# A change to a kernel

A Trainium2 kernel in raw Bass for eight cores. Each change is traced through the code before it is run; then its result is given, and at the end why.

## The inputs

From the reference program:

~~~python
kernel_name = 'mk_conv_preact_d1_conv_nchw64_92bac9'
_drawn_inputs = setup_inputs
def setup_inputs(seed: int = 0):
    np.random.seed(seed)
    _w = jnp.asarray
    def _rec_inputs():
        import jax
        import jax.numpy as jnp
        _gk = jax.random.key(seed)
        x = -0.000125 + 0.9999 * jax.random.normal(jax.random.fold_in(_gk, 1), (8, 64, 256, 256), jnp.float32)
        return x
    x = _rec_inputs()
    def _L0_conv_setup():
        import jax, jax.numpy as jnp
        import numpy as np
        P = 4
        key = jax.random.key(seed)
        k = jax.random.split(key, 6)
        B, C, H, W, HID = (8, 64, 256, 256, 256)
        return {'x': jax.random.normal(k[0], (B, C, H, W), dtype=jnp.float32), 'w1': jax.random.normal(k[1], (HID, C), dtype=jnp.float32) * 0.05, 'b1': jax.random.normal(k[2], (HID,), dtype=jnp.float32) * 0.05, 'w2': jax.random.normal(k[3], (C, HID), dtype=jnp.float32) * 0.05, 'b2': jax.random.normal(k[4], (C,), dtype=jnp.float32) * 0.05, 'cweight': jax.random.normal(k[5], (P, P // 2 + 1, C, 2), dtype=jnp.float32)}
    _L0_conv_all = _L0_conv_setup()
    _L0_conv_in = {k: v for k, v in _L0_conv_all.items() if k in ('w1', 'b1', 'w2', 'b2', 'cweight', )}
    del _L0_conv_all
    return {
        "x": x,
        "L0_conv_w1": _L0_conv_in["w1"],
        "L0_conv_b1": _L0_conv_in["b1"],
        "L0_conv_w2": _L0_conv_in["w2"],
        "L0_conv_b2": _L0_conv_in["b2"],
        "L0_conv_cweight": _L0_conv_in["cweight"],
    }
def setup_inputs(seed=0):
    import zlib
    import numpy as np
    out = dict(_drawn_inputs(seed))
    spreads = {}
    factors = {}
    for name, (base, spread) in spreads.items():
        noise = np.random.default_rng([zlib.crc32(name.encode()), seed]).standard_normal(out[name].shape)
        drawn = base * np.exp(spread * noise) if base else spread * noise
        out[name] = jnp.asarray(drawn.astype(out[name].dtype))
    for name, factor in factors.items():
        out[name] = (out[name] * factor).astype(out[name].dtype)
    return out
~~~

## The kernel

This version passes the check below.

~~~python
from contextlib import ExitStack
import numpy as np
import concourse.bass as bass
from concourse import mybir
F32 = mybir.dt.float32
F32R = mybir.dt.float32r
ALU = mybir.AluOpType
ACT = mybir.ActivationFunctionType
B, C, H, W, HID = 8, 64, 256, 256, 256
CORES = B
PATCH = 4
POS = PATCH * PATCH
EPS = 1e-5
P = 128
KH = HID // P
NI = 2
CW = 512
CHUNKS = H // PATCH
SQ = 32
BLK = CW // SQ
CH, CL = C // SQ, SQ
BATCH = 8
BATCHES = CHUNKS // BATCH
N = BATCH * BLK
GROUP = CW // N
GROUPS = CL // GROUP
PAIRS = GROUPS // 2
STAT = 6
FREQS = PATCH * (PATCH // 2 + 1) * 2 * 2
SEL = NI * CH * 2
FILTER_LOADS = 4
WEIGHT_LOADS = 4
LOADS = [(c, 4) for c in range(0, CHUNKS - 4, 4)] + [(c, 2) for c in range(CHUNKS - 4, CHUNKS, 2)]
WARM = 16
RING = 3
IN_FLIGHT = 4
def filter_tables():
    alpha = np.zeros((CH, FREQS, NI, CH, POS, 2))
    beta = np.zeros((CH, FREQS, POS))
    r, s = np.divmod(np.arange(POS), PATCH)
    f = 0
    for u in range(PATCH):
        for v in range(PATCH // 2 + 1):
            angle = 2 * np.pi * (u * r + v * s) / PATCH
            k = (2 if v == 1 else 1) / POS
            cos, sin = np.round(np.cos(angle)), np.round(np.sin(angle))
            for one, two in ((cos, cos), (sin, sin), (-cos, sin), (sin, cos)):
                for ch in range(CH):
                    alpha[ch, f, :, ch] = k * one[None, :, None]
                    beta[ch, f] = two
                f += 1
    return alpha.reshape(CH * FREQS, P), beta.reshape(CH * FREQS, POS)
def selections():
    i, ch, _, p = np.indices((NI, CH, POS, 2)).reshape(4, P)
    return np.stack([(i == a) & (ch == b) & (p == c)
                     for a in range(NI) for b in range(CH) for c in range(2)], axis=1)
def program(nc, x, xo, w1t, b1t, w2t, b2t, cwt, alphas, betas, sels, out):
    ctx = ExitStack()
    with ctx:
        def sb(name, shape, dt=F32):
            return ctx.enter_context(nc.sbuf_tensor(name, shape, dt))
        def ps(name, shape):
            return ctx.enter_context(nc.psum_tensor(name, shape, F32))
        def sem(name):
            return ctx.enter_context(nc.semaphore(name))
        image = sb("image", [P, CHUNKS, CW])
        xhi = sb("xhi", [P, RING, CW], F32R)
        xlo = sb("xlo", [P, RING, CW], F32R)
        hid = sb("hid", [P, 2, KH, NI, CW])
        ysb = sb("ysb", [P, 2, CW])
        sums = sb("sums", [P, PAIRS, 2, CW])
        wconv = sb("wconv", [P, CL, P])
        w1 = sb("w1", [P, HID])
        w1scaled = sb("w1scaled", [P, HID])
        w1hi = sb("w1hi", [P, HID], F32R)
        w1lo = sb("w1lo", [P, HID], F32R)
        w2 = sb("w2", [P, KH, C])
        b1 = sb("b1", [P, KH])
        b2 = sb("b2", [P, 1])
        cw = sb("cw", [CH * FREQS, CL])
        alpha = sb("alpha", [CH * FREQS, P])
        beta = sb("beta", [CH * FREQS, POS])
        scaled = sb("scaled", [CH * FREQS, CL, POS])
        sel = sb("sel", [P, SEL])
        stats = sb("stats", [P, CHUNKS, STAT])
        mv = sb("mv", [P, 2])
        other = sb("other", [P, 2])
        joined = sb("joined", [P, 2])
        group = sb("group", [P, 2])
        dist = sb("dist", [P, 1])
        nmean = sb("nmean", [P, 1])
        var = sb("var", [P, 1])
        rstd = sb("rstd", [P, 1])
        nhalf = sb("nhalf", [P, 1])
        spare = sb("spare", [P, 1])
        hps = ps("hps", [P, KH, NI, CW])
        yps = ps("yps", [P, 2, CW])
        zps = ps("zps", [P, 2, CW])
        filter_in = sem("filter_in")
        weights_in = sem("weights_in")
        x_in = [sem(f"x_in{n}") for n in range(IN_FLIGHT)]
        xo_in = [sem(f"xo_in{n}") for n in range(PAIRS)]
        x_out = [sem(f"x_out{n}") for n in range(PAIRS)]
        scaled_ready = sem("scaled_ready")
        taps_ready = sem("taps_ready")
        wconv_ready = sem("wconv_ready")
        nmean_ready = sem("nmean_ready")
        var_ready = sem("var_ready")
        rstd_ready = sem("rstd_ready")
        nhalf_ready = sem("nhalf_ready")
        w1_scaled = sem("w1_scaled")
        w1_cut = sem("w1_cut")
        hi_ready = sem("hi_ready")
        staged = sem("staged")
        mm1_done = sem("mm1_done")
        gelu_done = sem("gelu_done")
        mm2_done = sem("mm2_done")
        ycopied = sem("ycopied")
        transposed = sem("transposed")
        z_ready = sem("z_ready")
        z_added = sem("z_added")
        def turned(c):
            return image[:, c].rearrange("p (l b) -> p b l", b=BLK)
        def channel(b, l):
            return image[:, b * BATCH:(b + 1) * BATCH, l * BLK:(l + 1) * BLK]
        block = ctx.enter_context(nc.Block())
        @block.sync
        def _(sp):
            def load(piece):
                first, chunks = LOADS[piece]
                of = slice(first, first + chunks)
                sp.dma_start(image[:, of], x[:, of]).then_inc(x_in[piece % IN_FLIGHT], 16)
            def load_sums(n):
                sp.dma_start(sums[:, n % PAIRS], xo[:, n]).then_inc(xo_in[n % PAIRS], 16)
            for piece in range(IN_FLIGHT):
                load(piece)
            for piece in range(IN_FLIGHT, len(LOADS)):
                sp.wait_ge(x_in[piece % IN_FLIGHT], 16 * (piece // IN_FLIGHT))
                load(piece)
            for n in range(PAIRS):
                load_sums(n)
            pairs = BATCHES * PAIRS
            for n in range(pairs):
                sp.wait_ge(z_added, 2 * n + 2)
                sp.dma_start(out[:, n], sums[:, n % PAIRS]).then_inc(x_out[n % PAIRS], 16)
                before = n - 1
                if 0 <= before < pairs - PAIRS:
                    sp.wait_ge(x_out[before % PAIRS], 16 * (before // PAIRS + 1))
                    load_sums(before + PAIRS)
            for k in range(PAIRS):
                sp.wait_ge(x_out[k], 16 * BATCHES)
        @block.gpsimd
        def _(pool):
            pool.wait_ge(filter_in, 16 * FILTER_LOADS)
            nc.gpsimd.tensor_tensor(scaled[:], cw[:].unsqueeze(2).broadcast_to([CH * FREQS, CL, POS]),
                                    beta[:].unsqueeze(1).broadcast_to([CH * FREQS, CL, POS]),
                                    ALU.mult).then_inc(scaled_ready, 1)
            pool.wait_ge(nhalf_ready, 1)
            pool.wait_ge(var_ready, 1)
            nc.gpsimd.tensor_tensor(rstd[:], var[:], nhalf[:], ALU.pow).then_inc(rstd_ready, 1)
            pool.wait_ge(w1_scaled, 1)
            nc.gpsimd.tensor_tensor(w1lo[:], w1scaled[:], w1hi[:].bitcast(F32), ALU.subtract).then_inc(w1_cut, 1)
        @block.scalar
        def _(act):
            def gelu(c, k):
                act.wait_ge(mm1_done, KH * c + k + 1)
                nc.scalar.activation(hid[:, c % 2, k], hps[:, k], ACT.Gelu,
                                     bias=b1[:, k:k + 1]).then_inc(gelu_done, 1)
            def copy_y(c):
                act.wait_ge(mm2_done, c + 1)
                if c >= 2:
                    act.wait_ge(transposed, c - 1)
                nc.scalar.activation(ysb[:, c % 2], yps[:, c % 2], ACT.Identity,
                                     bias=b2[:, 0:1]).then_inc(ycopied, 1)
            for dst, src in ((cw, cwt), (beta, betas), (alpha, alphas), (sel, sels)):
                act.dma_start(dst[:], src).then_inc(filter_in, 16)
            for dst, src in ((w1, w1t), (w2, w2t), (b1, b1t), (b2, b2t)):
                act.dma_start(dst[:], src).then_inc(weights_in, 16)
            act.wait_ge(nhalf_ready, 1)
            nc.scalar.activation(spare[:], nhalf[:], ACT.Gelu)
            act.wait_ge(filter_in, 16 * FILTER_LOADS)
            act.wait_ge(taps_ready, 1)
            taps = zps[:, 0].rearrange("p (l o) -> p l o", o=POS)
            places = wconv[:].rearrange("p l (a o q) -> p a q l o", a=NI * CH, o=POS)
            for n in range(SEL):
                last = nc.scalar.activation(places[:, n // 2, n % 2], taps, ACT.Copy, scale=sel[:, n:n + 1])
            last.then_inc(wconv_ready, 1)
            act.wait_ge(weights_in, 16 * WEIGHT_LOADS)
            act.wait_ge(rstd_ready, 1)
            nc.scalar.activation(w1hi[:], w1[:], ACT.Copy, scale=rstd[:, 0:1])
            nc.scalar.activation(w1scaled[:], w1[:], ACT.Copy, scale=rstd[:, 0:1]).then_inc(w1_scaled, 1)
            for k in range(KH):
                gelu(0, k)
            for c in range(CHUNKS):
                if c + 1 < CHUNKS:
                    for k in range(KH):
                        gelu(c + 1, k)
                copy_y(c)
        @block.vector
        def _(dve):
            V = nc.vector
            def moments():
                def join(out, one, two, scale):
                    V.tensor_scalar(dist[:], one[:, 0:1], two[:, 0:1], scale, ALU.subtract, ALU.mult)
                    V.tensor_tensor(out[:], one[:], two[:], ALU.add)
                    dve.drain()
                    V.scalar_tensor_tensor(out[:, 1:2], dist[:], dist[:], out[:, 1:2], ALU.mult, ALU.add)
                    dve.drain()
                dve.drain()
                V.bn_aggr(mv[:], stats[:].rearrange("p u s -> p (u s)"))
                dve.drain()
                V.tensor_copy(other[0:C], mv[C:P])
                V.tensor_copy(other[C:P], mv[0:C])
                dve.drain()
                join(joined, mv, other, 0.5 ** 0.5)
                V.stream_shuffle(other[:], joined[:], [m ^ 1 for m in range(32)])
                dve.drain()
                join(group, joined, other, 0.5)
                V.tensor_scalar(var[:], group[:, 1:2], 0.25, EPS, ALU.mult, ALU.add).then_inc(var_ready, 1)
                V.tensor_scalar(nmean[:], group[:, 0:1], -0.25, None, ALU.mult).then_inc(nmean_ready, 1)
            def stage(c):
                if c == 0:
                    dve.wait_ge(nmean_ready, 1)
                if c >= RING:
                    dve.wait_ge(mm1_done, KH * (c - RING + 1))
                V.tensor_scalar(xhi[:, c % RING], image[:, c], nmean[:], None, ALU.add).then_inc(hi_ready, 1)
                dve.wait_ge(hi_ready, c + 1)
                V.scalar_tensor_tensor(xlo[:, c % RING], image[:, c], nmean[:], xhi[:, c % RING].bitcast(F32),
                                       ALU.add, ALU.subtract).then_inc(staged, 1)
            def transpose(c):
                dve.wait_ge(ycopied, c + 1)
                V.transpose(turned(c), ysb[:, c % 2]).then_inc(transposed, 1)
            def add_x(n):
                dve.wait_ge(z_ready, n + 1)
                if n % 2 == 0:
                    dve.wait_ge(xo_in[n // 2 % PAIRS], 16 * (n // 2 // PAIRS + 1))
                part = sums[:, n // 2 % PAIRS, n % 2]
                V.tensor_tensor(part, zps[:, n % 2], part, ALU.add).then_inc(z_added, 1)
            V.memset(nhalf[:], -0.5).then_inc(nhalf_ready, 1)
            for piece, (first, chunks) in enumerate(LOADS):
                dve.wait_ge(x_in[piece % IN_FLIGHT], 16 * (piece // IN_FLIGHT + 1))
                for c in range(first, first + chunks):
                    V.bn_stats(stats[:, c], image[:, c])
            moments()
            for c in range(RING):
                stage(c)
            for c in range(CHUNKS):
                if c > BATCH:
                    add_x(c - BATCH - 1)
                if c + RING < CHUNKS:
                    stage(c + RING)
                transpose(c)
            for n in range(CHUNKS - BATCH - 1, CHUNKS):
                add_x(n)
        @block.tensor
        def _(pe):
            T = nc.tensor
            def mm1(c, k):
                if k == 0:
                    pe.wait_ge(staged, c + 1)
                if c:
                    pe.wait_ge(gelu_done, KH * (c - 1) + k + 1)
                terms = ((w1hi, xhi), (w1hi, xlo), (w1lo, xhi))
                for t, (w, v) in enumerate(terms):
                    for i in range(NI):
                        rows = slice(i * C, (i + 1) * C)
                        last = T.matmul(hps[:, k, i], w[rows, k * P:(k + 1) * P], v[rows, c % RING],
                                        start=t == 0, stop=t == len(terms) - 1)
                last.then_inc(mm1_done, 1)
            def mm2(c, k):
                pe.wait_ge(gelu_done, KH * c + k + 1)
                if c >= 2 and k == 0:
                    pe.wait_ge(ycopied, c - 1)
                for i in range(NI):
                    last = T.matmul(yps[i * C:(i + 1) * C, c % 2], w2[:, k], hid[:, c % 2, k, i],
                                    start=k == 0, stop=k == KH - 1)
                if k == KH - 1:
                    last.then_inc(mm2_done, 1)
            def convolve(n):
                b, g = divmod(n, GROUPS)
                if g == 0:
                    pe.wait_ge(transposed, BATCH * (b + 1))
                if n >= 2:
                    pe.wait_ge(z_added, n - 1)
                for j in range(GROUP):
                    last = T.matmul(zps[:, n % 2, j * N:(j + 1) * N], wconv[:, g * GROUP + j],
                                    channel(b, g * GROUP + j), start=True, stop=True)
                last.then_inc(z_ready, 1)
            pe.wait_ge(filter_in, 16 * FILTER_LOADS)
            pe.wait_ge(scaled_ready, 1)
            T.matmul(zps[:, 0], alpha[:], scaled[:].rearrange("p l o -> p (l o)"),
                     start=True, stop=True).then_inc(taps_ready, 1)
            pe.wait_ge(wconv_ready, 1)
            last_load = len(LOADS) - 1
            pe.wait_ge(x_in[last_load % IN_FLIGHT], 16 * (last_load // IN_FLIGHT + 1))
            for _ in range(WARM):
                T.matmul(hps[:, 0, 0, 0:P], wconv[:, 0], wconv[:, 1], start=True, stop=True)
            pe.wait_ge(weights_in, 16 * WEIGHT_LOADS)
            pe.wait_ge(w1_cut, 1)
            for k in range(KH):
                mm1(0, k)
            for c in range(CHUNKS):
                if c + 1 < CHUNKS:
                    for k in range(KH):
                        mm1(c + 1, k)
                for k in range(KH):
                    mm2(c, k)
                if c >= BATCH:
                    convolve(c - BATCH)
            for n in range(CHUNKS - BATCH, CHUNKS):
                convolve(n)
def kernel(x, L0_conv_w1, L0_conv_b1, L0_conv_w2, L0_conv_b2, L0_conv_cweight):
    import concourse.bacc as bacc
    from concourse.bass_utils import run_bass_kernel_spmd
    w1t = np.asarray(L0_conv_w1).T
    alphas, betas = filter_tables()
    by_freq = np.asarray(L0_conv_cweight).reshape(PATCH, PATCH // 2 + 1, CH, CL, 2).transpose(2, 0, 1, 4, 3)
    shared = {
        "w1t": np.concatenate([w1t] * NI),
        "b1t": np.asarray(L0_conv_b1).reshape(KH, P).T,
        "w2t": np.asarray(L0_conv_w2).T.reshape(KH, P, C).transpose(1, 0, 2),
        "b2t": np.concatenate([np.asarray(L0_conv_b2)] * NI)[:, None],
        "cwt": np.repeat(by_freq.reshape(CH * FREQS // 2, CL), 2, axis=0),
        "alphas": alphas.astype(np.float32),
        "betas": betas.astype(np.float32),
        "sels": selections().astype(np.float32),
    }
    shared = {name: np.ascontiguousarray(a) for name, a in shared.items()}
    tiled = np.asarray(x).reshape(B, CH, CL, BATCHES, BATCH, PATCH, NI, BLK, 2, PATCH)
    placed = tiled.transpose(0, 6, 1, 2, 3, 4, 7, 5, 9, 8).reshape(B, P, CHUNKS, CW)
    onto = tiled.transpose(0, 6, 1, 5, 9, 8, 3, 2, 4, 7).reshape(B, P, BATCHES * PAIRS, 2, CW)
    maps = [{"x": np.ascontiguousarray(placed[b]), "xo": np.ascontiguousarray(onto[b]), **shared} for b in range(B)]
    nc = bacc.Bacc("TRN2", target_bir_lowering=False, num_devices=CORES)
    args = [nc.dram_tensor(name, a.shape, mybir.dt.from_np(a.dtype), kind="ExternalInput").ap()
            for name, a in maps[0].items()]
    out = nc.dram_tensor("out", (P, BATCHES * PAIRS, 2, CW), F32, kind="ExternalOutput").ap()
    program(nc, *args, out)
    result = run_bass_kernel_spmd(nc, maps, core_ids=list(range(CORES)))
    sums = np.stack([core["out"] for core in result.results])
    sums = sums.reshape(B, NI, CH, PATCH, PATCH, 2, BATCHES, CL, BATCH, BLK)
    return np.ascontiguousarray(sums.transpose(0, 2, 7, 6, 8, 3, 1, 9, 5, 4)).reshape(B, C, H, W)
~~~

## The check

Each version is built for the chip and then run in the instruction-level simulator with its race detector on. The run must end, and the outputs must be finite and agree with the reference within bounds. A version can fail by a data race, a semaphore race, a deadlock, NaN or inf, wrong values, a read of memory that it has not written, or a refusal by the build. The simulator fills memory that was never written with NaN and refuses most reads of bytes that still belong to an earlier tile.

## Change 1, to the kernel above

~~~diff
--- before.py
+++ after.py
@@ -22,12 +22,16 @@
 BATCH = 8
 BATCHES = CHUNKS // BATCH
 N = BATCH * BLK
-GROUP = CW // N
+GROUP = 2 * CW // N
 GROUPS = CL // GROUP
-PAIRS = GROUPS // 2
+HALVES = 2
+EVERY = BATCH // GROUPS
+SUMS = 4
+FIRST_LAST = (BATCHES - 1) * GROUPS
+BANKS = 8
 STAT = 6
 FREQS = PATCH * (PATCH // 2 + 1) * 2 * 2
-SEL = NI * CH * 2
+SEL = CH * 2
 FILTER_LOADS = 4
 WEIGHT_LOADS = 4
 LOADS = [(c, 4) for c in range(0, CHUNKS - 4, 4)] + [(c, 2) for c in range(CHUNKS - 4, CHUNKS, 2)]
@@ -51,9 +55,8 @@
                 f += 1
     return alpha.reshape(CH * FREQS, P), beta.reshape(CH * FREQS, POS)
 def selections():
-    i, ch, _, p = np.indices((NI, CH, POS, 2)).reshape(4, P)
-    return np.stack([(i == a) & (ch == b) & (p == c)
-                     for a in range(NI) for b in range(CH) for c in range(2)], axis=1)
+    _, ch, _, p = np.indices((NI, CH, POS, 2)).reshape(4, P)
+    return np.stack([(ch == a) & (p == b) for a in range(CH) for b in range(2)], axis=1)
 def program(nc, x, xo, w1t, b1t, w2t, b2t, cwt, alphas, betas, sels, out):
     ctx = ExitStack()
     with ctx:
@@ -68,8 +71,8 @@
         xlo = sb("xlo", [P, RING, CW], F32R)
         hid = sb("hid", [P, 2, KH, NI, CW])
         ysb = sb("ysb", [P, 2, CW])
-        sums = sb("sums", [P, PAIRS, 2, CW])
-        wconv = sb("wconv", [P, CL, P])
+        sums = sb("sums", [P, SUMS, NI, CW])
+        wconv = sb("wconv", [P, CL, C])
         w1 = sb("w1", [P, HID])
         w1scaled = sb("w1scaled", [P, HID])
         w1hi = sb("w1hi", [P, HID], F32R)
@@ -95,12 +98,12 @@
         spare = sb("spare", [P, 1])
         hps = ps("hps", [P, KH, NI, CW])
         yps = ps("yps", [P, 2, CW])
-        zps = ps("zps", [P, 2, CW])
+        zps = ps("zps", [P, NI, CW])
         filter_in = sem("filter_in")
         weights_in = sem("weights_in")
         x_in = [sem(f"x_in{n}") for n in range(IN_FLIGHT)]
-        xo_in = [sem(f"xo_in{n}") for n in range(PAIRS)]
-        x_out = [sem(f"x_out{n}") for n in range(PAIRS)]
+        xo_in = [sem(f"xo_in{n}") for n in range(SUMS)]
+        x_out = [sem(f"x_out{n}") for n in range(SUMS)]
         scaled_ready = sem("scaled_ready")
         taps_ready = sem("taps_ready")
         wconv_ready = sem("wconv_ready")
@@ -121,8 +124,10 @@
         z_added = sem("z_added")
         def turned(c):
             return image[:, c].rearrange("p (l b) -> p b l", b=BLK)
-        def channel(b, l):
-            return image[:, b * BATCH:(b + 1) * BATCH, l * BLK:(l + 1) * BLK]
+        def channel(b, l, i):
+            return image[i * C:(i + 1) * C, b * BATCH:(b + 1) * BATCH, l * BLK:(l + 1) * BLK]
+        def z_of(n):
+            return (zps[:], hps[:, 0], hps[:, 1], yps[:])[max(n - FIRST_LAST, 0) % (BANKS // NI)]
         block = ctx.enter_context(nc.Block())
         @block.sync
         def _(sp):
@@ -131,24 +136,24 @@
                 of = slice(first, first + chunks)
                 sp.dma_start(image[:, of], x[:, of]).then_inc(x_in[piece % IN_FLIGHT], 16)
             def load_sums(n):
-                sp.dma_start(sums[:, n % PAIRS], xo[:, n]).then_inc(xo_in[n % PAIRS], 16)
+                sp.dma_start(sums[:, n % SUMS], xo[:, n]).then_inc(xo_in[n % SUMS], 16)
             for piece in range(IN_FLIGHT):
                 load(piece)
             for piece in range(IN_FLIGHT, len(LOADS)):
                 sp.wait_ge(x_in[piece % IN_FLIGHT], 16 * (piece // IN_FLIGHT))
                 load(piece)
-            for n in range(PAIRS):
+            for n in range(SUMS):
                 load_sums(n)
-            pairs = BATCHES * PAIRS
-            for n in range(pairs):
-                sp.wait_ge(z_added, 2 * n + 2)
-                sp.dma_start(out[:, n], sums[:, n % PAIRS]).then_inc(x_out[n % PAIRS], 16)
+            groups = BATCHES * GROUPS
+            for n in range(groups):
+                sp.wait_ge(z_added, n + 1)
+                sp.dma_start(out[:, n], sums[:, n % SUMS]).then_inc(x_out[n % SUMS], 16)
                 before = n - 1
-                if 0 <= before < pairs - PAIRS:
-                    sp.wait_ge(x_out[before % PAIRS], 16 * (before // PAIRS + 1))
-                    load_sums(before + PAIRS)
-            for k in range(PAIRS):
-                sp.wait_ge(x_out[k], 16 * BATCHES)
+                if 0 <= before < groups - SUMS:
+                    sp.wait_ge(x_out[before % SUMS], 16 * (before // SUMS + 1))
+                    load_sums(before + SUMS)
+            for k in range(SUMS):
+                sp.wait_ge(x_out[k], 16 * (groups // SUMS))
         @block.gpsimd
         def _(pool):
             pool.wait_ge(filter_in, 16 * FILTER_LOADS)
@@ -181,7 +186,7 @@
             act.wait_ge(filter_in, 16 * FILTER_LOADS)
             act.wait_ge(taps_ready, 1)
             taps = zps[:, 0].rearrange("p (l o) -> p l o", o=POS)
-            places = wconv[:].rearrange("p l (a o q) -> p a q l o", a=NI * CH, o=POS)
+            places = wconv[:].rearrange("p l (a o q) -> p a q l o", a=CH, o=POS)
             for n in range(SEL):
                 last = nc.scalar.activation(places[:, n // 2, n % 2], taps, ACT.Copy, scale=sel[:, n:n + 1])
             last.then_inc(wconv_ready, 1)
@@ -232,10 +237,9 @@
                 V.transpose(turned(c), ysb[:, c % 2]).then_inc(transposed, 1)
             def add_x(n):
                 dve.wait_ge(z_ready, n + 1)
-                if n % 2 == 0:
-                    dve.wait_ge(xo_in[n // 2 % PAIRS], 16 * (n // 2 // PAIRS + 1))
-                part = sums[:, n // 2 % PAIRS, n % 2]
-                V.tensor_tensor(part, zps[:, n % 2], part, ALU.add).then_inc(z_added, 1)
+                dve.wait_ge(xo_in[n % SUMS], 16 * (n // SUMS + 1))
+                part = sums[:, n % SUMS]
+                V.tensor_tensor(part, z_of(n), part, ALU.add).then_inc(z_added, 1)
             V.memset(nhalf[:], -0.5).then_inc(nhalf_ready, 1)
             for piece, (first, chunks) in enumerate(LOADS):
                 dve.wait_ge(x_in[piece % IN_FLIGHT], 16 * (piece // IN_FLIGHT + 1))
@@ -245,12 +249,12 @@
             for c in range(RING):
                 stage(c)
             for c in range(CHUNKS):
-                if c > BATCH:
-                    add_x(c - BATCH - 1)
+                if c > BATCH and c % EVERY == 0:
+                    add_x((c - BATCH) // EVERY - 1)
                 if c + RING < CHUNKS:
                     stage(c + RING)
                 transpose(c)
-            for n in range(CHUNKS - BATCH - 1, CHUNKS):
+            for n in range(FIRST_LAST - 1, BATCHES * GROUPS):
                 add_x(n)
         @block.tensor
         def _(pe):
@@ -280,11 +284,17 @@
                 b, g = divmod(n, GROUPS)
                 if g == 0:
                     pe.wait_ge(transposed, BATCH * (b + 1))
-                if n >= 2:
-                    pe.wait_ge(z_added, n - 1)
+                if 1 <= n <= FIRST_LAST:
+                    pe.wait_ge(z_added, n)
+                elif n >= FIRST_LAST + BANKS // NI:
+                    pe.wait_ge(z_added, n - BANKS // NI + 1)
+                z = z_of(n)
                 for j in range(GROUP):
-                    last = T.matmul(zps[:, n % 2, j * N:(j + 1) * N], wconv[:, g * GROUP + j],
-                                    channel(b, g * GROUP + j), start=True, stop=True)
+                    m, h = divmod(j, HALVES)
+                    for i in range(NI):
+                        l = g * GROUP + j
+                        last = T.matmul(z[h * C:(h + 1) * C, i, m * N:(m + 1) * N],
+                                        wconv[i * C:(i + 1) * C, l], channel(b, l, i), start=True, stop=True)
                 last.then_inc(z_ready, 1)
             pe.wait_ge(filter_in, 16 * FILTER_LOADS)
             pe.wait_ge(scaled_ready, 1)
@@ -294,7 +304,7 @@
             last_load = len(LOADS) - 1
             pe.wait_ge(x_in[last_load % IN_FLIGHT], 16 * (last_load // IN_FLIGHT + 1))
             for _ in range(WARM):
-                T.matmul(hps[:, 0, 0, 0:P], wconv[:, 0], wconv[:, 1], start=True, stop=True)
+                T.matmul(hps[0:C, 0, 0, 0:P], wconv[:, 0], wconv[:, 1:3].rearrange("p l c -> p (l c)"), start=True, stop=True)
             pe.wait_ge(weights_in, 16 * WEIGHT_LOADS)
             pe.wait_ge(w1_cut, 1)
             for k in range(KH):
@@ -305,9 +315,10 @@
                         mm1(c + 1, k)
                 for k in range(KH):
                     mm2(c, k)
-                if c >= BATCH:
-                    convolve(c - BATCH)
-            for n in range(CHUNKS - BATCH, CHUNKS):
+                if c >= BATCH and c % EVERY == EVERY - 1:
+                    convolve((c - BATCH) // EVERY)
+            pe.wait_ge(ycopied, CHUNKS)
+            for n in range(FIRST_LAST, BATCHES * GROUPS):
                 convolve(n)
 def kernel(x, L0_conv_w1, L0_conv_b1, L0_conv_w2, L0_conv_b2, L0_conv_cweight):
     import concourse.bacc as bacc
@@ -328,14 +339,15 @@
     shared = {name: np.ascontiguousarray(a) for name, a in shared.items()}
     tiled = np.asarray(x).reshape(B, CH, CL, BATCHES, BATCH, PATCH, NI, BLK, 2, PATCH)
     placed = tiled.transpose(0, 6, 1, 2, 3, 4, 7, 5, 9, 8).reshape(B, P, CHUNKS, CW)
-    onto = tiled.transpose(0, 6, 1, 5, 9, 8, 3, 2, 4, 7).reshape(B, P, BATCHES * PAIRS, 2, CW)
+    turned = np.asarray(x).reshape(B, CH, GROUPS, GROUP // HALVES, HALVES, BATCHES, BATCH, PATCH, NI, BLK, 2, PATCH)
+    onto = turned.transpose(0, 4, 1, 7, 11, 10, 5, 2, 8, 3, 6, 9).reshape(B, P, BATCHES * GROUPS, NI, CW)
     maps = [{"x": np.ascontiguousarray(placed[b]), "xo": np.ascontiguousarray(onto[b]), **shared} for b in range(B)]
     nc = bacc.Bacc("TRN2", target_bir_lowering=False, num_devices=CORES)
     args = [nc.dram_tensor(name, a.shape, mybir.dt.from_np(a.dtype), kind="ExternalInput").ap()
             for name, a in maps[0].items()]
-    out = nc.dram_tensor("out", (P, BATCHES * PAIRS, 2, CW), F32, kind="ExternalOutput").ap()
+    out = nc.dram_tensor("out", (P, BATCHES * GROUPS, NI, CW), F32, kind="ExternalOutput").ap()
     program(nc, *args, out)
     result = run_bass_kernel_spmd(nc, maps, core_ids=list(range(CORES)))
     sums = np.stack([core["out"] for core in result.results])
-    sums = sums.reshape(B, NI, CH, PATCH, PATCH, 2, BATCHES, CL, BATCH, BLK)
-    return np.ascontiguousarray(sums.transpose(0, 2, 7, 6, 8, 3, 1, 9, 5, 4)).reshape(B, C, H, W)
+    sums = sums.reshape(B, HALVES, CH, PATCH, PATCH, 2, BATCHES, GROUPS, NI, GROUP // HALVES, BATCH, BLK)
+    return np.ascontiguousarray(sums.transpose(0, 2, 7, 9, 1, 6, 10, 3, 8, 11, 5, 4)).reshape(B, C, H, W)
~~~

### Trace

1. The diff, hunk by hunk.
 - Constants: GROUP = 2·512/128 = 8, GROUPS = 4, EVERY = 2, SUMS = 4, FIRST_LAST = 28, SEL = 4. PAIRS is removed.
 - `selections` drops the image half `i`.
 - `sums` becomes [P, 4, 2, 512]; `wconv` becomes [P, 32, 64]; `zps` is renamed in shape only (2 banks). `xo_in` and `x_out` are sized by SUMS.
 - `channel` takes `i`; new `z_of` picks zps, hps[:, 0], hps[:, 1] or yps.
 - The sync block counts 32 groups instead of 32 pairs.
 - ACT: `places` loses NI.
 - DVE: `add_x` handles 1024 columns per partition at a time, with a new schedule.
 - PE: `convolve` uses 64-row, 64-column tiles; the warm-up, the schedule and a `ycopied` wait change.
 - Host: `onto`, the `out` shape and the final transpose change.

2. Names. PAIRS was used in the shape of `sums`, in sync, `add_x`, the semaphore lists and the host; each of these lines is rewritten. The host's local `turned` is in `kernel`, separate from the function in `program`. No stale name remains.

3. Filter build. The transposed image partition is (i, ch, pos, p), since a 32-column block holds (r, s, half). `alpha` is identical for both i, so taps on both halves are right. `places` with a=CH gives [P, a, q, l, o]; n = 0..3 maps to a = n // 2, q = n % 2. `sels` stacks (ch == a) & (p == b) in that order and has 4 columns, as `sel` does. Are all bytes of `wconv` written? 2·2·32·16 = 2048 = 32·64 elements per partition, so yes; nonmatching selections write zero times finite taps. ACT's last copy carries `wconv_ready`, and PE waits on it before any use, as before.

4. Contraction. The old block diagonal had zeros across i; now rows i·64..i·64+63 of `wconv` multiply the same rows of the image. Output rows are (ch, o, q) for image half i. Stationary [64, 64], moving [64, 8, 16] with 128 columns, output [64, 128]: consistent. Both operands start at partition 0 or 64, and outputs start at 0 or 64, which are allowed tile positions.

5. Can two row tiles write one bank at once? The Trainium skill's PSUM page warns that different row tiles may not, whereas different column tiles may. `z[h*C:(h+1)*C, i, ...]` makes i the bank: rows 0–63 always go to bank 0 of the pair, rows 64–127 to bank 1. h only changes the column tile. In hps, mm1 also puts half i in bank i, so the reuse at n = 29 and 30 has the same row tile per bank. For yps, mm2 uses all 128 rows, but its results have been copied before n = 31. The layout closes this concern.

6. `start=True` with four disjoint column strips and two partition halves in a bank: each product is a lone matmul, so nothing is accumulated after a clear. The clear touches bits, not data. No partial sum is lost.

7. Does the single `last.then_inc(z_ready, 1)` cover all 16 matmuls? The TensorE page states that matmuls complete in program order, tiles included, so a single increment on the last is sound. It is h = 1, m = 3, i = 1 of the group.

8. Main PE schedule. Convolve runs at odd c ≥ 9: c = 9 gives n = 0, c = 11 gives n = 1, c = 63 gives 55 // 2 = 27. The tail runs 28..31. All 32 groups run once.
 DVE: c = 10 gives add_x(0), c = 62 gives 27 − 1 = 26, and the tail runs 27..31. All 32 run once, in order.

9. Deadlock on the single-buffered zps? Convolve(n), n = 1..28, waits `z_added >= n`, i.e. add_x(n−1), at DVE c = 8+2n. Convolve(n) stands at PE c = 9+2n. Before that add, DVE must finish transpose(7+2n), needing ycopied 8+2n, hence mm2(7+2n), plus ACT's gelu(8+2n), hence mm1(8+2n); both were issued at PE c = 7+2n. Example n = 1: convolve(1) at c = 11 needs add_x(0) at DVE c = 10, which needs convolve(0) at PE c = 9. mm1(12) at PE c = 11 needs stage(12), at DVE c = 9, which precedes add_x(0). No cycle.
 The batch edge: n = 4b waits transposed 8b+8 at PE c = 9+8b. Chunk 8b+7's transpose needs mm2(8b+7), already issued. That wait also closes.

10. The tail. Convolve(27) ends the c = 63 trip; DVE's add_x(27) follows transpose(63). PE then waits ycopied 64, fed by mm2(63), which precedes it. Convolve(28) waits transposed 64 and z_added 28, so zps is free. Are hps[:, 0] and hps[:, 1] free for n = 29, 30? mm2(63, k) waited `gelu_done` up to 128, and ycopied 64 comes later on ACT. Is yps free for n = 31? `pe.wait_ge(ycopied, CHUNKS)` covers the last copy. The `elif` at n ≥ 32 never runs, and no buffer recurs after 28. DVE reads of group 28 touch zps while PE writes hps: different banks. PSUM total is 4 + 2 + 2 = 8 banks, so no new space.

11. Image reads. Channel(b, l, i) reads chunks 8b..8b+7 after `transposed`; nothing later writes those chunks, and xhi/xlo staging of them was finished on DVE earlier. No race there.

12. `add_x`. part is sums[:, n % 4], [128, 2, 512]; z_of(n) is the same shape, two consecutive banks. One PSUM input and one SBUF input are legal for VectorE; the narrower write rule does not apply to an SBUF fp32 output. Wait for slot k: xo_in ≥ 16·(n // 4 + 1), e.g. n = 31: slot 3 at 128, its eighth load.
 Sync: iteration n waits z_added n+1, stores, then for before = n−1 < 28 waits x_out and loads before+4. At n = 1: x_out[0] ≥ 16, then load 4. At n = 28: before = 27, x_out[3] ≥ 112, load 31. Final waits: 16·8 = 128 per slot. add_x(4) needs load 4, which needs z_added 2 only. Each slot has one load and one store in flight, so no wait can be met by another DMA's parts.

13. Warm-up: `wconv[:, 0]` is [128, 64], moving 128 columns from two adjacent l, output hps[0:64, 0, 0, 0:128]. Shapes agree and the data is written by then. mm1 restarts with start=True on the same engine, and its first row tile overlaps the warm-up rows; the second writes another bank.

14. Host order. l = 8g + 2m + h in the kernel; `turned` splits CL as (GROUPS, 4, 2), the same. The `onto` order is B, h, ch, r, s, q, batches, g, NI, m, batch, blk: partitions 2·2·4·4·2 = 128, then n = 4b+g, then (i, 512). z has partition (h, ch, o, q) and free (i, m, batch, blk): equal. The output transpose (0,2,7,9,1,6,10,3,8,11,5,4) yields B, ch, g, m, h, batches, batch, r, NI, blk, q, s, which flattens to B, C, H, W. Correct.

15. Weighing. Every traced suspicion closes: the arithmetic is the same products with the zero blocks left out. The riskiest access is the tail's reuse of hps and yps for groups 29..31, closed by `pe.wait_ge(ycopied, CHUNKS)`; next is row tiling, closed by the bank index i. What is left is a builder limit on fp32 64×64 tiles, for which no printed line gives cause. The forecast is a pass.

Verdict before the run: it passes the check (chance of passing: 90 in 100).

### Result

The version passed the check. It also gave the right result on a Trainium2 chip.

## Why change 1 passed

A near version failed with a data race:

~~~text
PsumBankConflict: PSUM bank conflict (core 0): DVE READ(zps) and the earlier PE WRITE(zps) both use PSUM bank 6, partitions 0-31, and nothing orders them: the earlier instruction is PE instruction #198 and engine DVE is only synchronized with PE instructions through #181.
Prior Instruction I-1598 :  PE Matmult out=[dt.float32@zps_set+256:[[1024, 64], [1, 128]]] in=[dt.float32@image_set+64:[[32768, 64], [512, 8], [1, 16]], dt.float32@wconv_set+256:[[2048, 64], [1, 64]]] start_tensor_calc=True stop_tensor_calc=True tile_size=(64, 64) tile_position=(0, 0) 
[cut]
~~~

From that version to this one (the hunks that bear on the fault; 7 others are left out):

~~~diff
--- before.py
+++ after.py
@@ -97,5 +99,5 @@
         hps = ps("hps", [P, KH, NI, CW])
         yps = ps("yps", [P, 2, CW])
-        zps = ps("zps", [P, NI, 2, CW // 2])
+        zps = ps("zps", [P, NI, CW])
         filter_in = sem("filter_in")
         weights_in = sem("weights_in")
@@ -125,4 +127,6 @@
         def channel(b, l, i):
             return image[i * C:(i + 1) * C, b * BATCH:(b + 1) * BATCH, l * BLK:(l + 1) * BLK]
+        def z_of(n):
+            return (zps[:], hps[:, 0], hps[:, 1], yps[:])[max(n - FIRST_LAST, 0) % (BANKS // NI)]
         block = ctx.enter_context(nc.Block())
         @block.sync
@@ -234,8 +238,7 @@
             def add_x(n):
                 dve.wait_ge(z_ready, n + 1)
-                if n % 2 == 0:
-                    dve.wait_ge(xo_in[n // 2 % SUMS], 16 * (n // 2 // SUMS + 1))
-                part = sums[:, n // 2 % SUMS, n % 2].rearrange("p (i c) -> p i c", i=NI)
-                V.tensor_tensor(part, zps[:, :, n % 2], part, ALU.add).then_inc(z_added, 1)
+                dve.wait_ge(xo_in[n % SUMS], 16 * (n // SUMS + 1))
+                part = sums[:, n % SUMS]
+                V.tensor_tensor(part, z_of(n), part, ALU.add).then_inc(z_added, 1)
             V.memset(nhalf[:], -0.5).then_inc(nhalf_ready, 1)
             for piece, (first, chunks) in enumerate(LOADS):
@@ -282,16 +285,19 @@
                 if g == 0:
                     pe.wait_ge(transposed, BATCH * (b + 1))
-                if n >= 2:
-                    pe.wait_ge(z_added, n - 1)
+                if 1 <= n <= FIRST_LAST:
+                    pe.wait_ge(z_added, n)
+                elif n >= FIRST_LAST + BANKS // NI:
+                    pe.wait_ge(z_added, n - BANKS // NI + 1)
+                z = z_of(n)
                 for j in range(GROUP):
                     m, h = divmod(j, HALVES)
                     for i in range(NI):
                         l = g * GROUP + j
-                        last = T.matmul(zps[h * C:(h + 1) * C, i, n % 2, m * N:(m + 1) * N],
+                        last = T.matmul(z[h * C:(h + 1) * C, i, m * N:(m + 1) * N],
                                         wconv[i * C:(i + 1) * C, l], channel(b, l, i), start=True, stop=True)
                 last.then_inc(z_ready, 1)
             pe.wait_ge(filter_in, 16 * FILTER_LOADS)
             pe.wait_ge(scaled_ready, 1)
-            T.matmul(zps[:, 0].rearrange("p a c -> p (a c)"), alpha[:], scaled[:].rearrange("p l o -> p (l o)"),
+            T.matmul(zps[:, 0], alpha[:], scaled[:].rearrange("p l o -> p (l o)"),
                      start=True, stop=True).then_inc(taps_ready, 1)
             pe.wait_ge(wconv_ready, 1)
~~~

The passing kernel could most easily break by refilling the two `zps` banks while DVE still reads them. Each group now writes both banks, and every group n up to 28 uses the same pair.

`if 1 <= n <= FIRST_LAST: pe.wait_ge(z_added, n)` holds PE until `add_x(n-1)` has finished. In the other direction, `dve.wait_ge(z_ready, n + 1)` holds the read until group n's last matmul, and matmuls complete in program order. In the tail, `z_of` moves groups 29 to 31 to `hps[:, 0]`, `hps[:, 1]` and `yps`, after `pe.wait_ge(ycopied, CHUNKS)`.

The near version kept `zps` as `[P, NI, 2, CW // 2]`, with the half `n % 2` chosen inside each bank, and waited only `z_added >= n - 1`. Group n could therefore write one half while DVE read group n-1 from the other half of the same bank. The message shows this: PE writes at `zps_set+256`, the second half, and DVE reads bank 6, partitions 0-31, unordered. The Skill's PSUM page states the rule: engines collide by bank and quadrant, even at disjoint columns. In the original kernel the same wait was enough because `zps[:, n % 2]` was a separate bank.

The trace in hindsight. Steps 9 and 10 quote the deciding wait, but step 9 tests it only for deadlock and step 15 ranks the tail as riskiest; the near failure lies in the steady reuse of `zps`.

Step 9: "n = 1..28 ... at DVE c = 8+2n" is false at n = 28: c would be 64 for the add and 65 for convolve, both outside the loops; step 10 places them in the tails. The batch edge's "PE c = 9+8b" fails in the same way at b = 7.

Step 12: "needs z_added 2 only" holds for the count of adds, but leaves out that load 4 also waits `x_out[0]` at 16, which the step itself names at n = 1. "one load and one store in flight" is false: the waits allow at most one of them per slot.

The pass and the chip run settle step 15's doubt about 64×64 tiles.

To carry over. When a PSUM buffer's alternating halves move into one bank, or a double buffer becomes single, check that the producer waits for the reader of the immediately preceding group, because collisions go by bank and quadrant, not by column.
